# A change to a kernel

A Trainium2 kernel in raw Bass. Each change is traced through the code before it is run; then its result is given, and at the end why.

## The inputs

From the reference program:

~~~python
kernel_name = 'mk_decoder_postln_d1_seqx_r4_9bcf09'
~~~

The reference program's inputs, by name, type and shape:

~~~text
x: float32 [8, 256, 256]
ctx_1024: float32 [8, 120, 256]
L0_attn_Wq: float32 [4, 256, 256]
L0_attn_Wk: float32 [4, 256, 256]
L0_attn_Wv: float32 [4, 256, 256]
L0_attn_Wo: float32 [4, 256, 256]
L0_attn_bo: float32 [4, 256]
L0_attn_ln1_g: float32 [4, 256]
L0_attn_ln1_b: float32 [4, 256]
L0_attn_W1: float32 [4, 256, 1024]
L0_attn_b1: float32 [4, 1024]
L0_attn_W2: float32 [4, 1024, 256]
L0_attn_b2: float32 [4, 256]
L0_attn_ln2_g: float32 [4, 256]
L0_attn_ln2_b: float32 [4, 256]
L0_xattn_Wq: float32 [256, 1024]
L0_xattn_Wkv: float32 [256, 2048]
L0_xattn_Wout: float32 [1024, 256]
L0_xattn_bout: float32 [256]
L0_ffn_fc1_A: float32 [64, 256, 64]
L0_ffn_fc1_B: float32 [64, 64, 1024]
L0_ffn_fc2_A: float32 [64, 1024, 64]
L0_ffn_fc2_B: float32 [64, 64, 256]
L0_ffn_fc1_logits: float32 [64]
L0_ffn_fc2_logits: float32 [64]
~~~

## The kernel

This version passes the check below. Parts that the changes do not touch are left out, as marked.

~~~python
from contextlib import ExitStack
import concourse.bass as bass
from concourse import mybir
F32 = mybir.dt.float32
F32R = mybir.dt.float32r
BF16 = mybir.dt.bfloat16
I32 = mybir.dt.int32
ALU = mybir.AluOpType
ACT = mybir.ActivationFunctionType
AX_X = mybir.AxisListType.X
P = 128
B, T, D = 8, 256, 256
DC = D // P
DEPTH = 4
FF = 4 * D
FC = FF // P
E = 32
NH = 4
BUCKET = 64
TILES = 4
TOK = TILES * P
ITEMS = B * T // TOK
HB = E + 1
# ... lines 24 to 26 left out
NKV = 120
CB = 128
PRIMS, TOPK, RANK = 64, 32, 64
PAIRS = TOPK // 2
PASSES = ((0, 0), (1, 0), (0, 1))
def build(nc, x_in, Wq, Wk, Wv, Wo, bo, ln1_g, ln1_b, W1, b1, W2, b2, ln2_g, ln2_b,
          ctx_in, Wkv, Wout, bout, fc1_A, fc1_B, fc2_A, fc2_B, fc1_logits, fc2_logits, out):
    with ExitStack() as ctx:
        def sb(name, shape, dt=F32):
            return ctx.enter_context(nc.sbuf_tensor(name, shape, dt))
        def sem(name):
            return ctx.enter_context(nc.semaphore(name))
# ... lines 39 to 44 left out
        raw_f = sb("raw_f", [P, 2048])
        vec_a = sb("vec_a", [P, 3, D])
        vec_f = sb("vec_f", [P, 3, D])
        b1c = sb("b1c", [P, DEPTH * FC])
        b1_now = sb("b1_now", [P, FC])
        carrier = sb("carrier", [P, 3])
        b1_rows = sb("b1_rows", [DEPTH * FC, P])
        slot_mark = sb("slot_mark", [P, 2])
        loaded_mark = sb("loaded_mark", [P, ITEMS * TILES])
        ident = sb("ident", [P, P])
# ... lines 55 to 58 left out
        xt = [sb("xt1", [P, 2, DC, TOK], F32R), sb("xt2", [P, 2, DC, TOK], F32R)]
# ... lines 60 to 68 left out
        xh = [scratch[:, a:a + 1024].rearrange("p (t d) -> p t d", t=TILES) for a in (6688, 7712)]
# ... lines 70 to 84 left out
        ones64, earlier = top[:, 640:768], top[:, 768:832]
        chosen = top[:, 832:896].rearrange("p (f n) -> p f n", f=2)
        lcol, lmax, lexp, rank, lsum, lw = (sb(n, [PRIMS, 2]) for n in ("lcol", "lmax", "lexp", "rank", "lsum", "lw"))
        places_i, places = sb("places_i", [PRIMS, TOPK], I32), sb("places", [PRIMS, TOPK])
        own_i, own = sb("own_i", [PRIMS, 1], I32), sb("own", [PRIMS, 1])
        index = sb("index", [1, 2 * TOPK], I32)
        wcol = sb("wcol", [P, 2, PAIRS])
# ... lines 92 to 94 left out
        rstd = [sb("rstd1", [P, TILES]), sb("rstd2", [P, TILES])]
# ... lines 96 to 107 left out
        at = sb("at", [P, 2, DC, TOK], F32R)
# ... lines 109 to 112 left out
        def f_ht(p, i, m):
            if p % 2 == 0:
                return ht[:, i, m, :]
            if i == 0:
                part = m % 2
                return (ht_odd[:, part, :], kt[:, part, :], wo_flat[:, TOK * part:TOK * part + TOK],
                        wa_flat[:, TOK * (4 + part):TOK * (5 + part)])[m // 2]
            return at[:, m // 2, m % 2, :] if m < 4 else wa_flat[:, TOK * (m - 4):TOK * (m - 3)]
        A = ctx.enter_context(nc.psum_tensor("A", [P, 6, 512], F32))
        F = ctx.enter_context(nc.psum_tensor("F", [P, 2, 512], F32))
        x_loaded = [sem(f"x_loaded{p}") for p in range(ITEMS)]
        raw_qk_loaded, raw_tok_loaded, raw_wo_loaded = sem("raw_qk_loaded"), sem("raw_tok_loaded"), sem("raw_wo_loaded")
        raw_w1_loaded, raw_w2_loaded = sem("raw_w1_loaded"), sem("raw_w2_loaded")
        bias_loaded = [sem("bo_loaded"), sem("b2_loaded")]
        wa0_hi, wa_qk_ready = sem("wa0_hi"), sem("wa_qk_ready")
        vec_a_loaded, vec_f_loaded, b1_loaded = sem("vec_a_loaded"), sem("vec_f_loaded"), sem("b1_loaded")
        const_step, const_ready, zero_ready = sem("const_step"), sem("const_ready"), sem("zero_ready")
        wa_hi, wa_ready, wo_hi, wo_ready = sem("wa_hi"), sem("wa_ready"), sem("wo_hi"), sem("wo_ready")
        w1_hi, w1_ready, w2_hi, w2_ready = sem("w1_hi"), sem("w1_ready"), sem("w2_hi"), sem("w2_ready")
# ... lines 132 to 136 left out
        ln_ready = [sem("ln1_ready"), sem("ln2_ready")]
        biased = [sem("bo_added"), sem("b2_added")]
        xt_psum = [sem("xt1_psum"), sem("xt2_psum")]
        xt_hi = [sem("xt1_hi"), sem("xt2_hi")]
        xt_lo = [sem("xt1_lo"), sem("xt2_lo")]
        qk_psum, q_out, k_out = sem("qk_psum"), sem("q_out"), sem("k_out")
        tok_psum, tok_out = sem("tok_psum"), sem("tok_out")
        qmax_done, qsub_done, qexp_done, kexp_done = sem("qmax_done"), sem("qsub_done"), sem("qexp_done"), sem("kexp_done")
        qsum_done, qrec_done, qn_done, krelu_done, kf_done = (
            sem("qsum_done"), sem("qrec_done"), sem("qn_done"), sem("krelu_done"), sem("kf_done"))
        qnt_psum, qnt_out, ctx_psum, kcum_done, krec_done, ctxn_done, lin_psum, lin_hi, lin_lo = (
            sem("qnt_psum"), sem("qnt_out"), sem("ctx_psum"), sem("kcum_done"), sem("krec_done"),
            sem("ctxn_done"), sem("lin_psum"), sem("lin_hi"), sem("lin_lo"))
        s_psum, smax_done, exp_done = sem("s_psum"), sem("smax_done"), sem("exp_done")
        pt_psum, pt_out_act, pt_out_dve, pv_psum, prec_done, pspread_done, pnorm_psum, pnorm_out, aloc_done = (
            sem("pt_psum"), sem("pt_out_act"), sem("pt_out_dve"), sem("pv_psum"), sem("prec_done"),
            sem("pspread_done"), sem("pnorm_psum"), sem("pnorm_out"), sem("aloc_done"))
        al_hi, al_lo, wo_psum, res1 = sem("al_hi"), sem("al_lo"), sem("wo_psum"), sem("res1")
        h_psum, gelu_done, h_hi, h_lo, y_psum, res2 = (
            sem("h_psum"), sem("gelu_done"), sem("h_hi"), sem("h_lo"), sem("y_psum"), sem("res2"))
# ... lines 157 to 164 stand in the diff
        big_loaded = [sem(f"big_loaded{r}") for r in range(4)]
        small_loaded = [sem(f"small_loaded{r}") for r in range(4)]
# ... lines 167 to 177 left out
        RES2_0 = 4 * ITEMS
        def slot(p):
            return slice(TILES * p, TILES * p + TILES)
# ... lines 181 to 185 left out
        TOK_BANKS = (2, 3, 0, 1)
# ... lines 187 to 196 left out
        def load_a(sp, l, which):
            parts = (((Wq, 0, P, 0), (Wk, 0, P, P)), ((Wv, 0, D, 2 * P), (Wq, P, D, 4 * P), (Wk, P, D, 5 * P)),
                     ((Wo, 0, D, 6 * P),))[which]
            for w, lo, hi, at_col in parts:
                src = w[bass.ds(l, 1)].rearrange("a (c p) n -> p (a c) n", p=P)[:, :, lo:hi]
                sp.dma_start(raw_a[:, :, at_col:at_col + hi - lo], src).then_inc(
                    (raw_qk_loaded, raw_tok_loaded, raw_wo_loaded)[which], 16)
        def load_w1(sp, l, first=False):
            if not first:
                sp.wait_ge(w2_ready, l)
            sp.dma_start(raw_f[:, :].rearrange("p (c n) -> p c n", c=DC),
                         W1[bass.ds(l, 1)].rearrange("a (c p) n -> p (a c) n", p=P)).then_inc(raw_w1_loaded, 16)
        def load_w2(sp, l):
            sp.wait_ge(w1_ready, l + 1)
            sp.dma_start(raw_f[:, :].rearrange("p (c n) -> p c n", c=FC),
                         W2[bass.ds(l, 1)].rearrange("a (c p) n -> p (a c) n", p=P)).then_inc(raw_w2_loaded, 16)
# ... lines 213 to 219 stand in the diff
        def load_bias(sp, l, which, n=None):
            if n is not None:
                sp.wait_ge(biased[which], n + 1)
            row = (bo, b2)[which][bass.ds(l, 1)]
            sp.dma_start((vec_a, vec_f)[which][:, 2, :], row.broadcast_to([P, D])).then_inc(bias_loaded[which], 16)
# ... lines 225 to 231 stand in the diff
            for f, lg in enumerate((fc1_logits, fc2_logits)):
                sp.dma_start(lrow[:, f, :], lg.rearrange("(a n) -> a n", a=1).broadcast_to([PRIMS, PRIMS])).then_inc(logits_loaded, 16)
                sp.dma_start(lcol[:, f:f + 1], lg.rearrange("(p o) -> p o", o=1)).then_inc(logits_loaded, 16)
            def load_x(p):
                sp.dma_start(x[:, slot(p), :],
                             x_in[2 * p:2 * p + 2].rearrange("b (s p) d -> p (b s) d", p=P)).then_inc(x_loaded[p], 16)
# ... lines 238 to 247 left out
            for l in range(DEPTH - 1):
# ... lines 249 to 253 left out
                for which in range(2):
                    load_vec(sp, l + 1, which, 4 * l + 3)
                    load_bias(sp, l + 1, which, 4 * l + 3)
                load_w2(sp, l + 1)
# ... lines 258 to 264 stand in the diff
            sp.wait_ge(wo_psum, 8 * DEPTH)
            sp.dma_start(ctx_raw, ctx_in.rearrange("b t d -> t b d")).then_inc(ctx_loaded, 16)
            sp.wait_ge(wvt_psum, 4)
            sp.wait_ge(index_ready, 1)
# ... lines 269 to 272 left out
            def load_pair(f, g, r, ks, peel):
# ... lines 274 to 276 left out
                for j in range(2):
                    k = ks[2 * r + j]
                    rows = slice(RANK * j, RANK * j + RANK)
# ... lines 280 to 316 left out
        def split_lo(pool, pieces, hi_sem, ready, l):
            for k, (hi, low, src) in enumerate(pieces):
                pool.wait_ge(hi_sem, len(pieces) * l + k + 1)
                last = pool.tensor_tensor(low, src, hi.bitcast(F32), ALU.subtract)
            last.then_inc(ready, 1)
        def split(pool, pieces, hi_sem, ready, l):
            split_hi(pool, pieces, hi_sem)
            split_lo(pool, pieces, hi_sem, ready, l)
# ... lines 325 to 330 left out
        def split_wo(pool, l, n=None):
            pool.wait_ge(raw_wo_loaded, 16 * (l + 1))
            if n is not None:
                pool.wait_ge(wo_psum, 2 * n + 2)
            split(pool, [(wo[:, 0, c, :], wo[:, 1, c, :], raw_a[:, c, 768:1024]) for c in range(DC)], wo_hi, wo_ready, l)
        def split_w1(pool, l, n=None):
# ... lines 337 to 345 stand in the diff
        def split_w2_hi(pool, l, n=None):
            pool.wait_ge(raw_w2_loaded, 16 * (l + 1))
            if n is not None:
                pool.wait_ge(y_psum, 4 * n + 4)
            split_hi(pool, w2_pieces(), w2_hi)
        def split_w2_lo(pool, l):
            split_lo(pool, w2_pieces(), w2_hi, w2_ready, l)
        def pool_rstd(pool, i, n):
            pool.wait_ge(ln_var[i], n + 1)
# ... lines 355 to 361 stand in the diff
        def pool_h_lo(pool, n, m):
            pool.wait_ge(h_hi, FC * n + m + 1)
# ... lines 364 to 366 left out
        def _(pool):
# ... lines 368 to 391 left out
            pool.iota(own_i[:, :], pattern=[[0, 1]], base=0, channel_multiplier=1).then_inc(top_const, 1)
            pool.memset(ones64[:, :], 1.0).then_inc(top_const, 1)
            pool.memset(earlier[:, :], 1.0).then_inc(top_const, 1)
            pool.wait_ge(top_const, 4)
            pool.affine_select(out=earlier[:, :], in_=earlier[:, :], compare_op=ALU.is_gt, fill=0.0, base=0,
                               pattern=[[-1, PRIMS]], channel_multiplier=1).then_inc(top_const, 1)
# ... lines 398 to 412 stand in the diff
                    split_wo(pool, l + 1, n - 1)
                if p == ITEMS + 1 and attn:
# ... lines 415 to 423 stand in the diff
                    pool_rstd(pool, 0, n + 1)
                for m in range(FC) if mlp else ():
                    if m == 4 and nxt:
# ... lines 427 to 453 left out
            for p in range(ITEMS):
# ... lines 455 to 457 left out
                                       ALU.subtract).then_inc(f_h_lo, 1)
                if p:
# ... lines 460 to 467 stand in the diff
            dve.memset(carrier[:, 0:1], 0.0)
            for t in range(TILES):
# ... lines 470 to 472 left out
            dve.tensor_scalar(var[i][:, :], mv[i][:, :, 1], EPS, None, ALU.add).then_inc(ln_var[i], 1)
        def ln_scaled(dve, i, n, p, l):
            ln_moments(dve, i, n, p)
            ln_centred(dve, i, n, p, l)
        def ln_centred(dve, i, n, p, l):
            vec, loaded = ((vec_a, vec_a_loaded), (vec_f, vec_f_loaded))[i]
            dve.wait_ge(loaded, 32 * (l + 1))
            for t in range(TILES):
                last = dve.scalar_tensor_tensor(out=xh[i][:, t, :], in0=x[:, TILES * p + t, :], scalar=mv[i][:, t, 0:1],
                                                in1=vec[:, 0, :], op0=ALU.subtract, op1=ALU.mult)
            last.then_inc(ln_xhat[i], 1)
        def ln_shifted(dve, i, n):
            vec = (vec_a, vec_f)[i]
# ... lines 486 to 496 stand in the diff
            return F[:, i, :] if n == 1 else A[:, QK_BANKS[i], :]
        def dve_xt_lo(dve, i, n):
            for c in range(DC):
                dve.wait_ge(xt_hi[i], 2 * n + c + 1)
                lo(dve, xt[i][:, 1, c, :], xt_bank(i, c, n), xt[i][:, 0, c, :]).then_inc(xt_lo[i], 1)
# ... lines 502 to 511 left out
        def dve_features2(dve, n):
# ... lines 513 to 525 left out
        def dve_ctx(dve, n):
            dve.wait_ge(ctx_psum, n + 1)
            ps = A[:, 0:2, 0:3 * HB].rearrange("p b (j e) -> p b j e", j=3)
# ... lines 529 to 541 left out
        def dve_max(dve, n, b):
            dve.wait_ge(s_psum, 2 * n + b + 1)
            dve.tensor_reduce(smax[:, b, 0, :], A[:, 2:6, 0:P], AX_X, ALU.min)
            dve.tensor_reduce(smax[:, b, 1, :], A[:, 2:6, P:3 * P], AX_X, ALU.min).then_inc(smax_done, 1)
        def dve_pt(dve, n, b):
            for r in (1, 2):
                dve.wait_ge(pt_psum, 6 * n + 3 * b + r + 1)
                dve.tensor_copy(pt[b][:, r, :], A[:, PT_BANKS[b][r], :]).then_inc(pt_out_dve, 1)
# ... lines 550 to 556 left out
        def dve_al_lo(dve, n):
            dve.wait_ge(al_hi, n + 1)
            lo(dve, at[:, 1, 0, :], aloc[:, :], at[:, 0, 0, :]).then_inc(al_lo, 1)
        def dve_res1(dve, n, p):
            dve.wait_ge(biased[0], n + 1)
# ... lines 562 to 568 stand in the diff
            dve.wait_ge(y_psum, 4 * n + t + 1)
            xs = x[:, TILES * p + t, :]
            dve.tensor_tensor(xs, F[:, t % 2, 0:D], xs, ALU.add).then_inc(res2, 1)
        @block.vector
        def _(dve):
# ... lines 574 to 581 stand in the diff
                for t in range(TILES):
                    dve.memset(loaded_mark[:, TILES * p + t:TILES * p + t + 1], 0.0).then_inc(res2, 1)
            def top_start():
                dve.wait_ge(logits_loaded, 64)
                dve.wait_ge(top_const, 5)
# ... lines 587 to 594 left out
            def top_choose():
# ... lines 596 to 600 left out
                dve.tensor_reduce(rank[:, :], beats[:, :, :], AX_X, ALU.add).then_inc(top_step, 1)
                dve.wait_ge(top_step, 4)
                dve.wait_ge(top_exp, 1)
                dve.scalar_tensor_tensor(out=lexp[:, :], in0=rank[:, :], scalar=TOPK - 0.5, in1=lexp[:, :],
                                         op0=ALU.is_lt, op1=ALU.mult).then_inc(top_step, 1)
# ... lines 606 to 627 stand in the diff
            lo(dve, wa[:, 1, :, 0:2 * P], raw_a[:, :, 0:2 * P], wa[:, 0, :, 0:2 * P]).then_inc(wa_qk_ready, 1)
            dve_xt_lo(dve, 0, 0)
            for c in range(DC):
# ... lines 631 to 653 left out
            def norm_scale(q, p, tiles=range(TILES)):
                dve.wait_ge(t_rstd, q + 1)
                for t in tiles:
                    xs = x[:, bass.ds(TILES * p + t, 1), :].rearrange("p a d -> p (a d)")
# ... lines 658 to 760 left out
            def first_step():
                dve_features(dve, 0)
                dve_max(dve, 0, 0)
# ... lines 764 to 790 stand in the diff
                dve_pt(dve, 1, 0)
                dve.wait_ge(res2, 12)
                ln_scaled(dve, 0, 2, 2, 0)
                dve_pt(dve, 1, 1)
# ... lines 795 to 813 left out
            for u in range(2 * ITEMS):
# ... lines 815 to 818 left out
                xs = x[:, 2 * u:2 * u + 2, :].rearrange("p t d -> p (t d)")
# ... lines 820 to 832 left out
            def f_add(p, t):
                xs = x[:, TILES * p + t, :]
# ... lines 835 to 858 left out
        def act_xt_hi(act, i, n):
            for c in range(DC):
                act.wait_ge(xt_psum[i], 2 * n + c + 1)
                act.activation(xt[i][:, 0, c, :], xt_bank(i, c, n), ACT.Copy).then_inc(xt_hi[i], 1)
        def act_q(act, n):
            act.wait_ge(qk_psum, 2 * n + 1)
            act.activation(qT[:, :], qk_bank(n, 0), ACT.Copy).then_inc(q_out, 1)
        def act_k(act, n):
            act.wait_ge(qk_psum, 2 * n + 2)
# ... lines 868 to 874 stand in the diff
            act.wait_ge(tok_out, 4 * n + 4)
            act.activation(kexp[:, :, :], qk[:, :, P:2 * P], ACT.Exp).then_inc(kexp_done, 1)
            act.wait_ge(qsub_done, n + 1)
            act.activation(qexp[:, :, :], qexp[:, :, :], ACT.Exp).then_inc(qexp_done, 1)
        def act_qnt(act, n):
            act.wait_ge(qnt_psum, n + 1)
            act.activation(qnt[:, :], A[:, 0, :], ACT.Copy).then_inc(qnt_out, 1)
        def act_lin_hi(act, n):
            act.wait_ge(lin_psum, n + 1)
            act.activation(later_buckets(at[:, 0, 1, :]), later_buckets(A[:, 1, :]), ACT.Copy).then_inc(lin_hi, 1)
        def act_exp(act, n, b):
            act.wait_ge(smax_done, 2 * n + b + 1)
            for h in range(NH):
                for w, (a, z) in enumerate(((0, P), (P, 3 * P))):
                    last = act.activation(prob[b][:, h, a:z], A[:, 2 + h, a:z], ACT.Exp, bias=smax[:, b, w, h:h + 1],
                                          scale=-1.0, accum_out=psums[:, 2 * b + w, h:h + 1])
            last.then_inc(exp_done, 1)
        def act_pt(act, n, b):
            act.wait_ge(pt_psum, 6 * n + 3 * b + 1)
            act.activation(pt[b][:, 0, :], A[:, PT_BANKS[b][0], :], ACT.Copy).then_inc(pt_out_act, 1)
        def act_al_hi(act, n):
            act.wait_ge(aloc_done, n + 1)
            act.activation(at[:, 0, 0, :], aloc[:, :], ACT.Copy).then_inc(al_hi, 1)
        def act_pspread(act, n):
            act.wait_ge(prec_done, n + 1)
            act.activation(pnorm.rearrange("p (t h e) -> p t h e", t=TILES, h=NH),
                           precip[:, :, :].rearrange("p t (h o) -> p t h o", o=1).broadcast_to([P, TILES, NH, E]),
                           ACT.Copy).then_inc(pspread_done, 1)
        def act_pnorm(act, n):
            act.wait_ge(pnorm_psum, n + 1)
            act.activation(pnorm[:, :], A[:, 0, :], ACT.Copy).then_inc(pnorm_out, 1)
        def act_b1(act, l):
            act.activation(b1_now[:, :], b1c[:, bass.ds(l * FC, FC)], ACT.Copy).then_inc(b1_turn, 1)
            act.wait_ge(b1_turn, l + 1)
        def act_gelu(act, n, m):
            act.wait_ge(h_psum, FC * n + m + 1)
            act.wait_ge(h_lo, FC * n + m + 1)
            act.activation(hf[:, m % 2, :], F[:, m % 2, :], ACT.Gelu,
                           bias=b1_now[:, m:m + 1]).then_inc(gelu_done, 1)
            act.wait_ge(gelu_done, FC * n + m + 1)
            act.activation(ht[:, 0, m, :], hf[:, m % 2, :], ACT.Copy).then_inc(h_hi, 1)
        @block.scalar
        def _(act):
# ... lines 918 to 929 left out
            def pair_hi(f, kk, j, peel):
# ... lines 931 to 938 left out
                if f == 0:
                    act.activation(big[r][0], big_raw[:, raw, :], ACT.Copy, scale=w).then_inc(big_hi, 1)
                    act.wait_ge(at_psum, g + 1)
                    act.activation(small[r][0], A[:, 4 + r, 0:D], ACT.Copy).then_inc(small_hi, 1)
                else:
                    act.activation(small[r][0], small_raw[:, raw, :], ACT.Copy, scale=w).then_inc(small_hi, 1)
                    act.wait_ge(at_psum, g + 1)
# ... lines 946 to 958 stand in the diff
                    act_qnt(act, n)
                    act_exp(act, n, 1)
                else:
                    for k in range(4):
                        act.wait_ge(wvt_psum, k + 1)
                        act.activation(wvt[:, 2 * k:2 * k + 2, :].rearrange("p j i -> p (j i)"),
                                       A[:, WVT_BANKS[k], :], ACT.Copy).then_inc(wvt_out, 1)
# ... lines 966 to 978 stand in the diff
                    act_pnorm(act, n)
                    act_pt(act, n, 1)
# ... lines 981 to 989 left out
                if not attn:
                    pair_hi(0, 1, 1, True)
                gelu(7)
# ... lines 993 to 998 stand in the diff
                act.wait_ge(top_step, 2)
                for f in range(2):
                    last = act.activation(lexp[:, f:f + 1], lcol[:, f:f + 1], ACT.Exp, bias=lmax[:, f:f + 1])
                last.then_inc(top_exp, 1)
                act_tok(act, 0, 2)
                act_tok(act, 0, 3)
# ... lines 1005 to 1028 stand in the diff
                    step(l, p)
            step(DEPTH - 1, 2)
            step(DEPTH - 1, 3, nxt=False)
            step(DEPTH - 1, 4, attn=False, nxt=False)
# ... lines 1033 to 1038 left out
            for k in range(4):
                dst, src = w1_part(k)
# ... lines 1041 to 1050 left out
            for k in range(4):
                dst, src = w2_part(k)
                act.activation(dst(0), src, ACT.Copy).then_inc(comp_hi, 1)
            for p in range(ITEMS):
                for m in range(FC):
# ... lines 1056 to 1058 left out
                    if FC * p + m >= 2:
                        act.wait_ge(f_h_lo, FC * p + m - 1)
                    act.activation(hf[:, m % 2, :], F[:, m % 2, :], ACT.Gelu_apprx_tanh).then_inc(f_gelu, 1)
# ... lines 1062 to 1068 stand in the diff
        def product(pe, out, lhs, rhs):
            total = [(c, a, b) for c in range(DC) for a, b in PASSES]
            for k, (c, a, b) in enumerate(total):
                last = pe.matmul(out, lhs(a, c), rhs(b, c), start=k == 0, stop=k == len(total) - 1)
            return last
# ... lines 1074 to 1084 left out
        def pe_qk(pe, n, l, i):
# ... lines 1086 to 1093 left out
            product(pe, qk_bank(n, i), lambda a, c: wa[:, a, c, P * i:P * i + P],
                    lambda b, c: xt[0][:, b, c, :]).then_inc(qk_psum, 1)
        def pe_tok(pe, n, t):
            if t < 2:
                pe.wait_ge((q_out, k_out)[t], n + 1)
            if n == 0:
# ... lines 1100 to 1111 stand in the diff
            for h in range(NH):
                src = slice(BUCKET * (h % 2), BUCKET * (h % 2) + BUCKET)
# ... lines 1114 to 1124 left out
        def pe_qnt(pe, n):
            pe.wait_ge(kf_done, n + 1)
            pe.wait_ge(qn_done, n + 1)
            for t in range(TILES):
                last = pe.transpose(A[:, 0, P * t:P * t + P], qexp[:, t, :], ident[:, :])
            last.then_inc(qnt_psum, 1)
        def pe_ctx(pe, n):
# ... lines 1132 to 1143 left out
        def pe_lin(pe, n):
            for b in range(2):
                for u in range(1, 4):
                    cols = slice(b * T + u * BUCKET, b * T + (u + 1) * BUCKET)
                    for h in range(NH):
                        r = slice(E * h, E * h + E)
                        last = pe.matmul(A[r, 1, cols], ctxn[r, b, u - 1, 0:E], qnt[r, cols], start=True, stop=True)
            last.then_inc(lin_psum, 1)
        def pe_pt(pe, n, b):
            pe.wait_ge(exp_done, 2 * n + 2)
            for r in range(3):
                if b == 1 and r > 0:
                    pe.wait_ge((pt_out_act, pt_out_dve)[r - 1], (2 * n + 1, 4 * n + 1)[r - 1])
                for h in range(NH):
                    last = pe.transpose(A[:, PT_BANKS[b][r], P * h:P * h + P], prob[b][:, h, P * r:P * r + P], ident[:, :])
                last.then_inc(pt_psum, 1)
        def pe_pnorm(pe, n):
            pe.wait_ge(pspread_done, n + 1)
            for t in range(TILES):
                last = pe.transpose(A[:, 0, P * t:P * t + P], pnorm[:, P * t:P * t + P], ident[:, :])
            last.then_inc(pnorm_psum, 1)
        def pe_pv(pe, n):
# ... lines 1166 to 1174 left out
            last.then_inc(pv_psum, 1)
        def pe_wo(pe, n, l):
# ... lines 1177 to 1184 stand in the diff
        def pe_h(pe, n, m, l, first=False):
            if m == 0:
                pe.wait_ge(w1_ready, l + 1)
                first_product(pe, F[:, 0, :], lambda a, c: w1[:, a, c, 0:P],
                              lambda b, c: xt[1][:, b, c, :], 1, n).then_inc(h_psum, 1)
                return
            if m >= 2:
                pe.wait_ge(gelu_done, FC * n + m - 1)
            product(pe, F[:, m % 2, :], lambda a, c: w1[:, a, c, P * m:P * m + P],
                    lambda b, c: xt[1][:, b, c, :]).then_inc(h_psum, 1)
        def pe_y(pe, n, t, l):
# ... lines 1196 to 1203 left out
            for k, (c, a, b) in enumerate(passes):
                last = pe.matmul(F[:, t % 2, 0:D], ht[:, a, c, P * t:P * t + P], w2[:, b, c, :],
                                 start=k == 0, stop=k == len(passes) - 1)
            last.then_inc(y_psum, 1)
        @block.tensor
# ... lines 1209 to 1224 stand in the diff
                    for f in range(2):
                        last = pe.matmul(bank[:, 128 + 32 * j + 16 * f:144 + 32 * j + 16 * f], lw_wide[:, f, :],
# ... lines 1227 to 1258 stand in the diff
                for k in range(4):
                    for j in (2 * k, 2 * k + 1):
                        for c in range(DC):
# ... lines 1262 to 1313 left out
            def compose(f):
# ... lines 1315 to 1320 left out
                if f == 0:
                    pe.wait_ge(res2, RES2_0 + 16 * DEPTH)
                    turn(1, 0, 0)
                else:
# ... lines 1325 to 1345 stand in the diff
                    pe_qnt(pe, n)
                    pe_s(pe, n, 1)
                    pe.wait_ge(qnt_out, n + 1)
                    pe_ctx(pe, n)
                    y(3)
                else:
                    y(0)
                    context()
                    y(1)
# ... lines 1355 to 1374 stand in the diff
                    pe.wait_ge(wvo_out, 2)
                    turn(0, 0, 0)
# ... lines 1377 to 1388 left out
                if nxt:
                    pe_qk(pe, n + 1, lx, 0)
                    pe_qk(pe, n + 1, lx, 1)
# ... lines 1392 to 1398 stand in the diff
            step(DEPTH - 1, 2)
            step(DEPTH - 1, 3, nxt=False)
            step(DEPTH - 1, 4, attn=False, nxt=False)
# ... lines 1402 to 1420 left out
            for u in range(2 * ITEMS):
# ... lines 1422 to 1425 left out
                for t in range(2):
                    for c in range(DC):
                        rows = ctxt[:, c, u, :] if t == 0 else ctxt[:, c, u, NKV:NKV + 1].broadcast_to([P, P])
# ... lines 1429 to 1487 left out
~~~

## The check

Each version is built for the chip and then run in the instruction-level simulator with its race detector on. The run must end, and the outputs must be finite and agree with the reference within bounds. A version can fail by a data race, a semaphore race, a deadlock, NaN or inf, wrong values, a read of memory that it has not written, or a refusal by the build. The simulator fills memory that was never written with NaN and refuses most reads of bytes that still belong to an earlier tile. The race detector takes semaphore waits and drains, with what follows from them, as order. Queue order serves between TensorE's matmuls and transposes, except in the row-tile case below; on another engine it does not order a compute instruction's write after an earlier compute instruction's read, whatever the distance. It also counts as data races, when nothing orders them, two engines on one PSUM bank and 32-partition quadrant, reads included; two matmuls from different row tiles of one tiling mode into one bank and quadrant; and two Pool instructions in which different Q7 cores both read or both write the same 16 partitions, the cores being counted from each operand's start partition. A wait on an engine's compute instruction covers its earlier compute instructions. Most reads of SBUF or PSUM bytes last written under another tensor's name are refused, padding included.

## Change 1, to the kernel above

~~~diff
--- before.py
+++ after.py
@@ -157,8 +157,8 @@
         top_wcol_psum = sem("top_wcol_psum")
         b1_turn = sem("b1_turn")
         stored, b1_psum, b1_ready = sem("stored"), sem("b1_psum"), sem("b1_ready")
-        logits_loaded, top_const, top_step, top_exp, top_sum, top_w, top_idx, top_wcol, index_ready = (
-            sem(n) for n in ("logits_loaded", "top_const", "top_step", "top_exp", "top_sum", "top_w", "top_idx",
+        logits_loaded, top_const, top_step, top_exp, top_w, top_idx, top_wcol, index_ready = (
+            sem(n) for n in ("logits_loaded", "top_const", "top_step", "top_exp", "top_w", "top_idx",
                              "top_wcol", "index_ready"))
         x0_loaded, wv_loaded, wout_loaded, ctx_loaded, bout_loaded = (
             sem(n) for n in ("x0_loaded", "wv_loaded", "wout_loaded", "ctx_loaded", "bout_loaded"))
@@ -213,7 +213,7 @@
         def load_vec(sp, l, which, n=None):
             dst, src, loaded = ((vec_a, (ln1_g, ln1_b), vec_a_loaded), (vec_f, (ln2_g, ln2_b), vec_f_loaded))[which]
             if n is not None:
-                sp.wait_ge(ln_ready[which], n + 1)
+                sp.wait_ge(ln_ready[which], TILES * (n + 1))
             for i, s in enumerate(src):
                 row = s[bass.ds(l, 1)]
                 sp.dma_start(dst[:, i, :], row.broadcast_to([P, D])).then_inc(loaded, 16)
@@ -225,7 +225,8 @@
         block = ctx.enter_context(nc.Block())
         @block.sync
         def _(sp):
-            sp.dma_start(x[:, slot(0), :], x_in[0:2].rearrange("b (s p) d -> p (b s) d", p=P)).then_inc(x_loaded[0], 16)
+            for b in range(2):
+                sp.dma_start(x[:, 2 * b:2 * b + 2, :], x_in[b].rearrange("(s p) d -> p s d", p=P)).then_inc(x_loaded[0], 16)
             load_vec(sp, 0, 0)
             load_a(sp, 0, 0)
             load_a(sp, 0, 1)
@@ -258,7 +259,7 @@
             sp.wait_ge(wo_ready, DEPTH)
             sp.dma_start(wout_raw, Wout.rearrange("(j p) n -> p j n", p=P)).then_inc(wout_loaded, 16)
             sp.wait_ge(biased[0], 4 * DEPTH)
-            sp.wait_ge(ln_ready[0], 4 * DEPTH)
+            sp.wait_ge(ln_ready[0], TILES * ITEMS * DEPTH)
             sp.dma_start(vec_a[:, 0, :], bout.rearrange("(a n) -> a n", a=1).broadcast_to([P, D])).then_inc(bout_loaded, 16)
             sp.wait_ge(w2_ready, DEPTH)
             sp.dma_start(wv_raw, Wkv.rearrange("(c p) n -> p c n", p=P)[:, :, 1024:2048]).then_inc(wv_loaded, 16)
@@ -337,9 +338,10 @@
             pool.wait_ge(raw_w1_loaded, 16 * (l + 1))
             if n is not None:
                 pool.wait_ge(h_psum, FC * n + FC)
+            split(pool, w1_pieces(), w1_hi, w1_ready, l)
+        def w1_pieces():
             hi, low = (w1[:, i].rearrange("p c n -> p (c n)") for i in range(2))
-            split(pool, [(hi[:, a:a + TOK], low[:, a:a + TOK], raw_f[:, a:a + TOK]) for a in range(0, 2048, TOK)],
-                  w1_hi, w1_ready, l)
+            return [(hi[:, a:a + TOK], low[:, a:a + TOK], raw_f[:, a:a + TOK]) for a in range(0, 2048, TOK)]
         def w2_pieces():
             hi, low = (w2[:, i].rearrange("p c n -> p (c n)") for i in range(2))
             return [(hi[:, a:a + TOK], low[:, a:a + TOK], raw_f[:, a:a + TOK]) for a in range(0, 2048, TOK)]
@@ -355,7 +357,7 @@
             pool.tensor_tensor(rstd[i][:, :], var[i][:, :], minus_half[:, :], ALU.pow).then_inc(ln_rstd[i], 1)
         def pool_bias(pool, i, n, p):
             vec = (vec_a, vec_f)[i]
-            pool.wait_ge(ln_ready[i], n + 1)
+            pool.wait_ge(ln_ready[i], TILES * (n + 1))
             pool.wait_ge(bias_loaded[i], 16 * (n // ITEMS + 1))
             pool.tensor_tensor(x[:, slot(p), :], x[:, slot(p), :], vec[:, 2:3, :].broadcast_to([P, TILES, D]),
                                ALU.add).then_inc(biased[i], 1)
@@ -398,15 +400,17 @@
             pool_rstd(pool, 0, 1)
             pool.wait_ge(zero_ready, 1)
             pool.wait_ge(top_const, 5)
-            pool.wait_ge(qn_done, 1)
+            pool.wait_ge(top_step, 6)
+            split_wo(pool, 0)
+            split_lo(pool, w1_pieces(), w1_hi, w1_ready, 0)
             pool_bias(pool, 0, 0, 0)
-            split_wo(pool, 0)
             pool_bias(pool, 0, 1, 1)
-            split_w1(pool, 0)
             def step(l, p, attn=True, nxt=True, mlp=True, out=True):
                 n = ITEMS * l + p
                 if mlp:
                     pool_rstd(pool, 1, n - 1)
+                if not out:
+                    split_w2_lo(pool, 0)
                 if p == ITEMS - 1 and attn and nxt:
                     split_wa(pool, l + 1, n)
                 if p == ITEMS and attn:
@@ -415,9 +419,6 @@
                     split_w1(pool, l + 1, n - 2)
                 if mlp:
                     pool_bias(pool, 1, n - 1, (p - 1) % ITEMS)
-                if mlp and not out:
-                    split_w2_hi(pool, 0)
-                    split_w2_lo(pool, 0)
                 if p == ITEMS + 1 and attn:
                     split_w2_hi(pool, l + 1, n - 2)
                 if nxt:
@@ -460,8 +461,10 @@
                     inverse_std(2 * ITEMS + p - 1)
             for b in range(2):
                 inverse_std(3 * ITEMS - 1 + b, slice(2 * b, 2 * b + 2))
-        def ln_moments(dve, i, n, p):
+        def ln_moments(dve, i, n, p, first=False):
             for t in range(TILES):
+                if first and t % 2 == 0:
+                    dve.wait_ge(x_loaded[0], 16 + 8 * t)
                 last = dve.bn_stats(stats[i][:, t, :], x[:, TILES * p + t, :])
             last.then_inc(ln_stats[i], 1)
             dve.wait_ge(ln_stats[i], n + 1)
@@ -486,11 +489,14 @@
             dve.wait_ge(ln_rstd[i], n + 1)
             dve.wait_ge(ln_xhat[i], n + 1)
             for t in range(TILES):
-                last = dve.scalar_tensor_tensor(out=xh[i][:, t, :], in0=xh[i][:, t, :], scalar=rstd[i][:, t:t + 1],
-                                                in1=vec[:, 1, :], op0=ALU.mult, op1=ALU.add)
-            last.then_inc(ln_ready[i], 1)
+                dve.scalar_tensor_tensor(out=xh[i][:, t, :], in0=xh[i][:, t, :], scalar=rstd[i][:, t:t + 1],
+                                         in1=vec[:, 1, :], op0=ALU.mult, op1=ALU.add).then_inc(ln_ready[i], 1)
         def lo(dve, dst, src, hi):
             return dve.tensor_tensor(dst, src, hi.bitcast(F32), ALU.subtract)
+        def tok_bank(n, t):
+            return F[:, t, :] if n == 1 and t < 2 else A[:, t - 2 if n == 1 else TOK_BANKS[t], :]
+        def wo_bank(n, s):
+            return F[:, s, :] if n == 0 else A[:, 4 + s, :]
         def xt_bank(i, c, n=None):
             return F[:, c, :] if i == 1 or n == 1 else A[:, 4 + c, :]
         def qk_bank(n, i):
@@ -562,7 +568,7 @@
             for s in range(2):
                 dve.wait_ge(wo_psum, 2 * n + s + 1)
                 xs = x[:, TILES * p + 2 * s:TILES * p + 2 * s + 2, :].rearrange("p t d -> p (t d)")
-                dve.tensor_tensor(xs, A[:, 4 + s, :], xs, ALU.add).then_inc(res1, 1)
+                dve.tensor_tensor(xs, wo_bank(n, s), xs, ALU.add).then_inc(res1, 1)
         def dve_res2(dve, n, p, t):
             if t == 0:
                 dve.wait_ge(biased[1], n + 1)
@@ -574,8 +580,8 @@
             for i in range(2):
                 last = dve.memset(at[:, i, 1, :].bitcast(F32), 0.0)
             last.then_inc(zero_ready, 1)
-            dve.wait_ge(x_loaded[0], 16)
-            ln_scaled(dve, 0, 0, 0, 0)
+            ln_moments(dve, 0, 0, 0, True)
+            ln_centred(dve, 0, 0, 0, 0)
             ln_shifted(dve, 0, 0)
             def mark_loaded(p):
                 dve.wait_ge(x_loaded[p], 16)
@@ -606,22 +612,21 @@
                 for f in range(2):
                     last = dve.tensor_scalar(chosen[:, f, :], places[:, :], rank[:, f:f + 1], None, ALU.is_equal)
                 last.then_inc(top_step, 1)
-                dve.wait_ge(top_sum, 1)
-                dve.reciprocal(lsum[:, :], F[0:PRIMS, 1, 0:2]).then_inc(top_step, 1)
+            def top_weigh():
+                dve.wait_ge(top_idx, 1)
+                dve.reciprocal(lsum[:, :], A[0:PRIMS, 0, 0:2]).then_inc(top_step, 1)
+                dve.tensor_copy(index[:, :], A[0:1, 0, 64:64 + 2 * TOPK]).then_inc(index_ready, 1)
                 dve.wait_ge(top_step, 7)
                 dve.tensor_tensor(lw[:, :], lexp[:, :], lsum[:, :], ALU.mult).then_inc(top_step, 1)
                 dve.wait_ge(top_step, 8)
                 for f in range(2):
                     last = dve.tensor_scalar(lw_wide[:, f, :], ones64[:, :], lw[:, f:f + 1], None, ALU.mult)
                 last.then_inc(top_w, 1)
-            def top_index():
-                dve.wait_ge(top_idx, 1)
-                dve.tensor_copy(index[:, :], F[0:1, 1, 64:64 + 2 * TOPK]).then_inc(index_ready, 1)
             def top_columns():
                 dve.wait_ge(top_wcol_psum, 1)
                 for j in range(2):
                     rows = slice(RANK * j, RANK * j + RANK)
-                    last = dve.tensor_copy(wcol[rows, :, :], F[rows, 1, 128 + 32 * j:160 + 32 * j].rearrange(
+                    last = dve.tensor_copy(wcol[rows, :, :], A[rows, 0, 128 + 32 * j:160 + 32 * j].rearrange(
                         "p (f k) -> p f k", f=2))
                 last.then_inc(top_wcol, 1)
             dve.wait_ge(wa0_hi, 1)
@@ -764,27 +769,27 @@
                 dve_xt_lo(dve, 0, 1)
                 dve_features2(dve, 0)
                 dve_max(dve, 0, 1)
+                top_choose()
                 dve_ctx(dve, 0)
-                top_choose()
+                top_weigh()
                 dve_prec(dve, 0)
+                top_columns()
+                dve_pt(dve, 0, 0)
                 dve_lin_lo(dve, 0)
-                dve_pt(dve, 0, 0)
                 dve_pt(dve, 0, 1)
-                top_index()
                 dve_aloc(dve, 0)
                 dve_al_lo(dve, 0)
             def second_step():
                 dve_features(dve, 1)
+                dve_max(dve, 1, 0)
+                dve_features2(dve, 1)
                 dve_res1(dve, 0, 0)
                 dve.wait_ge(res1, 2)
                 ln_moments(dve, 1, 0, 0)
-                dve_max(dve, 1, 0)
-                dve_features2(dve, 1)
+                dve_max(dve, 1, 1)
+                dve_ctx(dve, 1)
                 ln_centred(dve, 1, 0, 0, 0)
-                dve_max(dve, 1, 1)
                 ln_shifted(dve, 1, 0)
-                dve_ctx(dve, 1)
-                top_columns()
                 dve_prec(dve, 1)
                 dve_xt_lo(dve, 1, 0)
                 dve_lin_lo(dve, 1)
@@ -868,7 +873,9 @@
             act.activation(kT[:, :], qk_bank(n, 1), ACT.Copy, scale=-SCALE).then_inc(k_out, 1)
         def act_tok(act, n, t):
             act.wait_ge(tok_psum, 4 * n + t + 1)
-            ps = A[:, TOK_BANKS[t], :]
+            if n == 1 and t == 0:
+                act.wait_ge(pv_psum, 1)
+            ps = tok_bank(n, t)
             act.activation(v8[:, t, :, 0:E], ps[:, 0:2 * P].rearrange("p (h e) -> p h e", e=E), ACT.Copy)
             act.activation(qk[:, t, :], ps[:, 2 * P:4 * P], ACT.Copy).then_inc(tok_out, 1)
         def act_features(act, n):
@@ -946,13 +953,13 @@
                     for s in range(2):
                         last = act.activation(big[r][0][:, 512 * s:512 * s + 512], (F, A)[r][:, 4 * r + s, :], ACT.Copy)
                     last.then_inc(big_hi, 1)
-            def step(l, p, attn=True, nxt=True, mlp=True, tok=True):
+            def step(l, p, attn=True, nxt=True):
                 n = ITEMS * l + p
                 def gelu(*chunks):
-                    for m in chunks if mlp else ():
+                    for m in chunks:
                         act_gelu(act, n - 1, m)
                 if attn:
-                    for t in range(TILES) if tok else ():
+                    for t in range(TILES):
                         act_tok(act, n, t)
                     act_features(act, n)
                     act_exp(act, n, 0)
@@ -966,13 +973,12 @@
                     for c in range(DC):
                         act.wait_ge(wvo_psum, c + 1)
                         act.activation(wvo[:, c, :], A[:, 4 + c, 0:D], ACT.Copy).then_inc(wvo_out, 1)
-                if mlp:
-                    act_xt_hi(act, 1, n - 1)
+                act_xt_hi(act, 1, n - 1)
                 if attn:
                     act_lin_hi(act, n)
                     act_pspread(act, n)
                     act_pt(act, n, 0)
-                if mlp and p % ITEMS == 1:
+                if p % ITEMS == 1:
                     act_b1(act, l + p // ITEMS)
                 gelu(0, 1)
                 if attn:
@@ -993,6 +999,9 @@
                 if nxt:
                     act_q(act, n + 1)
                     act_k(act, n + 1)
+            def weight_hi(pieces, hi_sem):
+                for hi, low, src in pieces:
+                    act.activation(hi, src, ACT.Copy).then_inc(hi_sem, 1)
             def first_step():
                 act_tok(act, 0, 0)
                 act_tok(act, 0, 1)
@@ -1005,24 +1014,56 @@
                 act_features(act, 0)
                 act_xt_hi(act, 0, 1)
                 act_exp(act, 0, 0)
-                act_qnt(act, 0)
+                act.wait_ge(b1_psum, 1)
+                act.activation(b1c[:, :], A[:, 0, 0:DEPTH * FC], ACT.Copy).then_inc(b1_ready, 1)
+                act.wait_ge(raw_w1_loaded, 16)
+                weight_hi(w1_pieces()[0:1], w1_hi)
                 act.wait_ge(s_psum, 2)
                 act_q(act, 1)
+                act_qnt(act, 0)
+                weight_hi(w1_pieces()[1:2], w1_hi)
+                act_exp(act, 0, 1)
                 act_k(act, 1)
-                act_exp(act, 0, 1)
-                act_lin_hi(act, 0)
                 act_pspread(act, 0)
                 act_pt(act, 0, 0)
-                act.wait_ge(b1_psum, 1)
-                act.activation(b1c[:, :], F[:, 0, 0:DEPTH * FC], ACT.Copy).then_inc(b1_ready, 1)
+                act_lin_hi(act, 0)
+                weight_hi(w1_pieces()[2:3], w1_hi)
+                act_pt(act, 0, 1)
+                weight_hi(w1_pieces()[3:4], w1_hi)
+                act_pnorm(act, 0)
+                act_tok(act, 1, 0)
+                act_tok(act, 1, 1)
+                act_al_hi(act, 0)
+                act_tok(act, 1, 2)
+                act_tok(act, 1, 3)
+            def second_step():
+                act_features(act, 1)
+                act_exp(act, 1, 0)
+                act_qnt(act, 1)
+                act.wait_ge(raw_w2_loaded, 16)
+                weight_hi(w2_pieces(), w2_hi)
+                act_exp(act, 1, 1)
+                act_lin_hi(act, 1)
+                act_xt_hi(act, 1, 0)
+                act_pspread(act, 1)
+                act_pt(act, 1, 0)
                 act.wait_ge(b1_ready, 1)
-                act_pnorm(act, 0)
-                act_pt(act, 0, 1)
-                act_al_hi(act, 0)
-                for t in range(TILES):
-                    act_tok(act, 1, t)
+                act_b1(act, 0)
+                for m in (0, 1):
+                    act_gelu(act, 0, m)
+                act_pnorm(act, 1)
+                act_pt(act, 1, 1)
+                for m in (2, 3, 4):
+                    act_gelu(act, 0, m)
+                act_al_hi(act, 1)
+                act_gelu(act, 0, 5)
+                act_xt_hi(act, 0, 2)
+                act_gelu(act, 0, 6)
+                act_gelu(act, 0, 7)
+                act_q(act, 2)
+                act_k(act, 2)
             first_step()
-            step(0, 1, tok=False)
+            second_step()
             act.wait_ge(top_wcol, 1)
             for l in range(DEPTH - 1):
                 for p in range(2, ITEMS + 2):
@@ -1062,7 +1103,7 @@
         def pe_xt(pe, i, n, chunks=range(DC)):
             for c in chunks:
                 if c == 0:
-                    pe.wait_ge(ln_ready[i], n + 1)
+                    pe.wait_ge(ln_ready[i], TILES * (n + 1))
                 for t in range(TILES):
                     last = pe.transpose(xt_bank(i, c, n)[:, P * t:P * t + P], xh[i][:, t, P * c:P * c + P], ident[:, :])
                 last.then_inc(xt_psum[i], 1)
@@ -1100,12 +1141,13 @@
                 pe.wait_ge(wa_ready, 1)
             if n == 1 and t >= 2:
                 pe.wait_ge((pnorm_out, aloc_done)[t - 2], 1)
-            product(pe, A[:, TOK_BANKS[t], :], lambda a, c: xt[0][:, a, c, P * t:P * t + P],
+            product(pe, tok_bank(n, t), lambda a, c: xt[0][:, a, c, P * t:P * t + P],
                     lambda b, c: wa[:, b, c, 2 * P:6 * P]).then_inc(tok_psum, 1)
         def pe_s(pe, n, b):
             if b == 0:
-                pe.wait_ge(tok_out, 4 * n + 2)
-                if type(n) is not int or n > 0:
+                if n != 1:
+                    pe.wait_ge(tok_out, 4 * n + 2)
+                if n > 1:
                     pe.wait_ge(res1, 2 * n)
             else:
                 pe.wait_ge(exp_done, 2 * n + 1)
@@ -1177,8 +1219,10 @@
             pe.wait_ge(al_lo, n + 1)
             pe.wait_ge(lin_lo, n + 1)
             pe.wait_ge(wo_ready, l + 1)
+            if n == 0:
+                pe.wait_ge(tok_out, 6)
             for t in range(TILES):
-                last = product(pe, A[:, 4 + t // 2, D * (t % 2):D * (t % 2) + D], lambda a, c: at[:, a, c, P * t:P * t + P],
+                last = product(pe, wo_bank(n, t // 2)[:, D * (t % 2):D * (t % 2) + D], lambda a, c: at[:, a, c, P * t:P * t + P],
                                lambda b, c: wo[:, b, c, :])
                 if t % 2:
                     last.then_inc(wo_psum, 1)
@@ -1209,16 +1253,21 @@
         def _(pe):
             pe.wait_ge(const_ready, 1)
             pe.wait_ge(zero_ready, 1)
+            def first_xt():
+                for t in range(TILES):
+                    pe.wait_ge(ln_ready[0], t + 1)
+                    for c in range(DC):
+                        last = pe.transpose(xt_bank(0, c)[:, P * t:P * t + P], xh[0][:, t, P * c:P * c + P], ident[:, :])
+                        if t == TILES - 1:
+                            last.then_inc(xt_psum[0], 1)
             def top_k():
-                bank = F[:, 1, :]
-                pe.wait_ge(k_out, 2)
-                pe.wait_ge(top_step, 5)
-                pe.matmul(bank[0:PRIMS, 0:2], ones64[:, 0:PRIMS], lexp[:, :], start=True, stop=True).then_inc(top_sum, 1)
-                pe.wait_ge(top_step, 7)
+                bank = A[:, 0, :]
+                pe.wait_ge(top_step, 6)
+                pe.matmul(bank[0:PRIMS, 0:2], ones64[:, 0:PRIMS], lexp[:, :], start=True, stop=True)
                 both = chosen[:, :, :].rearrange("i f k -> i (f k)")
                 pe.matmul(bank[0:1, 64:64 + 2 * TOPK], own[:, :], both, start=True, stop=True).then_inc(top_idx, 1)
             def top_columns():
-                bank = F[:, 1, :]
+                bank = A[:, 0, :]
                 pe.wait_ge(top_w, 1)
                 pe.wait_ge(index_ready, 1)
                 for j in range(2):
@@ -1227,32 +1276,62 @@
                                          chosen[:, f, :].rearrange("i (k j) -> i j k", j=2)[:, j, :], start=True, stop=True)
                 last.then_inc(top_wcol_psum, 1)
             def first_step():
-                pe_xt(pe, 0, 0)
+                first_xt()
                 for i in range(2):
                     pe_qk(pe, 0, 0, i)
                 for t in range(TILES):
                     pe_tok(pe, 0, t)
                 pe_s(pe, 0, 0)
                 pe_xt(pe, 0, 1)
-                for i in range(2):
-                    pe_qk(pe, 1, 0, i)
+                pe.wait_ge(tok_out, 3)
+                pe.wait_ge(b1_loaded, 16)
+                pe.transpose(A[:, 0, 0:DEPTH * FC], b1_rows[:, :], ident[0:DEPTH * FC, 0:DEPTH * FC]).then_inc(b1_psum, 1)
+                pe_qk(pe, 1, 0, 0)
+                pe_s(pe, 0, 1)
+                pe.wait_ge(b1_ready, 1)
                 pe_qnt(pe, 0)
-                pe_s(pe, 0, 1)
+                pe_qk(pe, 1, 0, 1)
                 pe.wait_ge(qnt_out, 1)
                 pe_ctx(pe, 0)
                 pe.wait_ge(ctxn_done, 1)
                 pe_lin(pe, 0)
                 top_k()
-                pe.wait_ge(q_out, 2)
-                pe.wait_ge(b1_loaded, 16)
-                pe.transpose(F[:, 0, 0:DEPTH * FC], b1_rows[:, :], ident[0:DEPTH * FC, 0:DEPTH * FC]).then_inc(b1_psum, 1)
+                pe_tok(pe, 1, 0)
+                top_columns()
                 pe_pt(pe, 0, 0)
+                pe.wait_ge(top_wcol, 1)
                 pe_pnorm(pe, 0)
                 pe_pt(pe, 0, 1)
+                pe_tok(pe, 1, 1)
                 pe_pv(pe, 0)
-                for t in range(TILES):
-                    pe_tok(pe, 1, t)
+                pe_tok(pe, 1, 2)
+                pe_tok(pe, 1, 3)
+                pe_s(pe, 1, 0)
                 pe_wo(pe, 0, 0)
+            def second_step():
+                pe_qnt(pe, 1)
+                pe_s(pe, 1, 1)
+                pe.wait_ge(qnt_out, 2)
+                pe_ctx(pe, 1)
+                pe.wait_ge(ctxn_done, 2)
+                pe_lin(pe, 1)
+                pe_xt(pe, 1, 0)
+                pe_pt(pe, 1, 0)
+                for m in range(2):
+                    pe_h(pe, 0, m, 0)
+                pe_pnorm(pe, 1)
+                pe_pt(pe, 1, 1)
+                for m in range(2, 4):
+                    pe_h(pe, 0, m, 0)
+                pe_pv(pe, 1)
+                for m in range(4, 6):
+                    pe_h(pe, 0, m, 0)
+                pe_xt(pe, 0, 2)
+                for m in range(6, 8):
+                    pe_h(pe, 0, m, 0)
+                for i in range(2):
+                    pe_qk(pe, 2, 0, i)
+                pe_wo(pe, 1, 0)
             def context():
                 pe.wait_ge(wv_loaded, 16)
                 pe.wait_ge(res1, 8 * DEPTH)
@@ -1325,21 +1404,18 @@
                     pe.wait_ge(big_lo, 2 * PAIRS - 1)
                     f_xt(0)
                 multiply(f, PAIRS - 1, PAIRS - 1, False, True)
-            def step(l, p, attn=True, nxt=True, mlp=True, out=True, tok=True):
+            def step(l, p, attn=True, nxt=True):
                 n = ITEMS * l + p
                 la, lm, lx = (l + j // ITEMS for j in (p, p - 1, p + 1))
                 def h(*chunks):
-                    for m in chunks if mlp else ():
+                    for m in chunks:
                         pe_h(pe, n - 1, m, lm)
                 def y(t):
-                    if out:
-                        pe_y(pe, n - 2, t, l)
-                if attn:
-                    for t in range(TILES) if tok else ():
+                    pe_y(pe, n - 2, t, l)
+                if attn:
+                    for t in range(TILES):
                         pe_tok(pe, n, t)
                     pe_s(pe, n, 0)
-                    if not tok:
-                        top_columns()
                     y(0)
                     y(1)
                     y(2)
@@ -1355,20 +1431,13 @@
                     value_output()
                     y(2)
                     y(3)
-                if mlp:
-                    if not tok:
-                        pe.wait_ge(b1_ready, 1)
-                        pe.wait_ge(top_wcol, 1)
-                    if out:
-                        pe.wait_ge(res2, RES2_0 + 4 * (n - 1) - 1)
-                    pe_xt(pe, 1, n - 1, (0,))
+                pe.wait_ge(res2, RES2_0 + 4 * (n - 1) - 1)
+                pe_xt(pe, 1, n - 1, (0,))
                 if attn:
                     pe.wait_ge(ctxn_done, n + 1)
                     pe_lin(pe, n)
-                if mlp:
-                    if out:
-                        pe.wait_ge(res2, RES2_0 + 4 * (n - 1))
-                    pe_xt(pe, 1, n - 1, (1,))
+                pe.wait_ge(res2, RES2_0 + 4 * (n - 1))
+                pe_xt(pe, 1, n - 1, (1,))
                 if attn:
                     pe_pt(pe, n, 0)
                 else:
@@ -1392,7 +1461,7 @@
                 if attn:
                     pe_wo(pe, n, la)
             first_step()
-            step(0, 1, out=False, tok=False)
+            second_step()
             for l in range(DEPTH - 1):
                 for p in range(2, ITEMS + 2):
                     step(l, p)
~~~

### Trace

1. Hunks in order.
- Semaphores: `top_sum` goes.
- `load_vec`, `pool_bias`, `pe_xt` and the SP wait for bout scale `ln_ready` by TILES; `ln_shifted` now increments once per tile.
- SP: the item 0 load becomes two DMAs, halves `x[:, 0:2]` and `x[:, 2:4]`, both on `x_loaded[0]`.
- Pool: `w1_pieces` split out; `qn_done` wait becomes `top_step` 6; layer 0 w1/w2 high parts leave Pool.
- DVE: `ln_moments(first)` waits on `x_loaded[0]` at 16, then 32; `tok_bank` and `wo_bank` appear; top-k moves from F bank 1 to A bank 0; first and second steps are reordered.
- ACT: `weight_hi`, a b1 copy from A bank 0, a new `second_step`, and a `pv_psum` wait in `act_tok`.
- PE: `first_xt`, b1 transpose into A0, item 1 tokens in F0, F1, A0, A1, item 0 Wo in F, new `second_step`, waits dropped in `pe_s`.

2. Per-tile `ln_ready`. For n=0 it reaches 1, 2, 3, 4; `pe_xt` for n=1 waits 8, and the bout load waits 4·4·4=64, the total over 16 norms. `first_xt` waits t+1 for tile t and transposes both chunks of that tile; only t=3 increments `xt_psum[0]`, once for c=0 and once for c=1, matching `2 * n + c + 1`. All increments come from DVE in order. These counts agree.

3. Item 0 load. SP issues, with no wait between, `x_in[0]` into tiles 0–1 and `x_in[1]` into tiles 2–3, each `.then_inc(x_loaded[0], 16)`. DVE runs `dve.wait_ge(x_loaded[0], 16 + 8 * t)` at t=0 (value 16) and t=2 (value 32). At 32 everything has arrived, so tiles 2 and 3 are sound. At 16, is it the first DMA that has arrived?

4. The Trainium skill's DMA page says that a DMA's 16 counts come from engines that finish independently, that completion is not first-in first-out per issuing engine, and that with two DMAs in flight on one semaphore an intermediate total does not show which bytes landed. Value 16 can be made of the second DMA's 16, or of some from each. Nothing printed between the two `dma_start` calls makes the second wait for the first. So `bn_stats` of `x[:, 0, :]` after the wait at 16 is not tied to the DMA that writes it. This wait can be met by different increments. The before version had a single DMA and waited for its full 16, so the ambiguity is new.

5. Could another semaphore carry the order? Before `ln_moments(dve, 0, 0, 0, True)`, the printed DVE lines are memsets and `zero_ready`; neither involves SP's load. Other semaphores shared by several DMAs and visible here are waited on at the full sum: `loaded` at 32·(l+1) for two rows, `logits_loaded` at 64 for four. Only `x_loaded[0]` is waited on part-way with both transfers in flight. The finding stands.

6. w1 high parts on ACT. Four `weight_hi` calls give `w1_hi` 1 to 4 after `raw_w1_loaded` 16; Pool's `split_lo` waits 1 to 4, then `w1_ready` becomes 1. ACT's fourth piece follows `act_pt(act, 0, 1)`, which does not need Pool's w1. Pool's `top_step` 6 comes from `top_choose`, ahead of `dve_ctx`. No cycle. w2: SP's `load_w2` needs `w1_ready` 1, ACT waits `raw_w2_loaded` 16, and Pool's `split_w2_lo` waits `w2_hi` 4. It runs after `pool_rstd(pool, 1, 0)`, which needs DVE's `ln_moments(dve, 1, 0, 0)`, which needs item 0's Wo and `biased[0]`. Wo needs `wo_ready`, set earlier on Pool. This closes too.

7. A bank 0 in `first_step`. Item 0 token 2 uses it (`TOK_BANKS[2]` is 0); PE waits `tok_out` 3, then transposes b1. ACT copies and raises `b1_ready`; PE waits for it before `pe_qnt`. `qnt_out` 1 precedes `pe_ctx`, and `ctxn_done` 1 precedes `top_k`. DVE's copies end in `index_ready`, after the reciprocal; `top_columns` on PE waits `index_ready` and `top_w`. `top_wcol` 1 precedes `pe_pnorm`, and `pnorm_out` 1 precedes `pe_tok(1, 2)`. Each reader has a wait behind it. PT_BANKS is left out, so `pe_pt(pe, 0, 0)` beside A0 is not checked here.

8. F banks. `pe_tok(1, 0)` waits `q_out` 2 and `pe_tok(1, 1)` waits `k_out` 2, which frees F0 and F1 of item 1's q and k. `pe_wo(0)` into F waits `tok_out` 6, which is two item 1 tokens beyond item 0's four. `pe_xt(1, 0)` waits `ln_ready[1]` 4, which follows `dve_res1` reading F through `wo_bank(0, s)`. Later items return to A4 and A5 in both writer and reader.

9. Deadlock over `pv_psum`: ACT stops at `act_tok(1, 0)` until `pe_pv(0)`, but `act_pt(0, 1)` and `act_pnorm(0)` precede it on ACT, and PE's `pe_tok(1, 1)` needs only `k_out` 2, already raised. PE's `pe_tok(1, 3)` waits `aloc_done` 1 from DVE, which does not need ACT's later tokens. `pe_s(1, 0)` without its `tok_out` wait no longer meets item 1 tokens in A2 or A3, since those moved. `top_step` runs to 8: `lexp` 5, `chosen` 6, reciprocal 7, `lw` 8, matching the waits.

10. Second step: `pe_h` for m=0..7, and `act_gelu` in the same order, with b1 copied by `act_b1(act, 0)` after `b1_ready`. PE issues `pe_h` 0 and 1 before `pe_pnorm(1)`, and ACT gelus 0 and 1 before `act_pnorm(1)`. That matches. Several waits inside `pe_pv` and `first_product` are left out and are not guessed at.

11. Weighing: the bank moves and the new ACT splits close in the printed waits. One fault is left, at the very start: the wait at 16 on `x_loaded[0]` with two unordered DMAs adding 16 each. It could also be reported as a data race on x tiles 0–1, but its form is a wait that different increments can satisfy. The forecast is a semaphore race; the remaining doubt is whether the detector treats two DMAs of one queue as ordered.

Verdict before the run: it fails with a semaphore race (chance of passing: 17 in 100).

### Result

The version failed with a semaphore race.

~~~text
SemaphoreRace: DVE (I-1450) waits for semaphore $100 x_loaded0 >= 16, which can be met by SP (I-52) (incremented it to 16) and also by SP (I-53) (incremented it to 32): on hardware the wait may pass after either.
~~~

## Trying a fix

Steps 3 and 4 found it: DVE I-1450 is the wait for `x_loaded0` >= 16, and SP I-52 and I-53 are the two half loads. Each half needs its own semaphore, waited for at its full 16; this keeps the early start.

~~~diff
--- before.py
+++ after.py
@@ -157,4 +157,5 @@
         top_wcol_psum = sem("top_wcol_psum")
         b1_turn = sem("b1_turn")
+        x_half_loaded = sem("x_half_loaded")
         stored, b1_psum, b1_ready = sem("stored"), sem("b1_psum"), sem("b1_ready")
         logits_loaded, top_const, top_step, top_exp, top_w, top_idx, top_wcol, index_ready = (
@@ -227,5 +228,6 @@
         def _(sp):
             for b in range(2):
-                sp.dma_start(x[:, 2 * b:2 * b + 2, :], x_in[b].rearrange("(s p) d -> p s d", p=P)).then_inc(x_loaded[0], 16)
+                sp.dma_start(x[:, 2 * b:2 * b + 2, :], x_in[b].rearrange("(s p) d -> p s d", p=P)).then_inc(
+                    (x_loaded[0], x_half_loaded)[b], 16)
             load_vec(sp, 0, 0)
             load_a(sp, 0, 0)
@@ -465,5 +467,5 @@
             for t in range(TILES):
                 if first and t % 2 == 0:
-                    dve.wait_ge(x_loaded[0], 16 + 8 * t)
+                    dve.wait_ge((x_loaded[0], x_half_loaded)[t // 2], 16)
                 last = dve.bn_stats(stats[i][:, t, :], x[:, TILES * p + t, :])
             last.then_inc(ln_stats[i], 1)
~~~

Each wait now counts one DMA alone, so 16 means that its half has landed. Later users of x follow `ln_ready`, which comes after both waits. The new semaphore takes the place of the removed `top_sum`, so the number is that of the passing kernel. A left-out wait on `x_loaded[0]` at 16 would still pass, though it would cover only half the item. The larger risk is a PSUM or ordering fault in the reordered steps that the first message hid. Chance of passing: 82 in 100.

The patched version passed the check.

The run confirms the cause: with one semaphore per half and each wait at its full 16, the check passes, though the patched version was not run on a chip. The patch cures the fault and gives up nothing of the early start. The forecast's "Later users of x follow `ln_ready`" is false for `ln_centred`, which reads x before `ln_ready` rises; it is still behind both load waits. Whether a left-out line waits on `x_loaded[0]` is not printed, so the remark on such a wait stays a condition.

## Why change 1 failed

The deciding rule is in the message and in the Trainium skill's DMA page: the engines of a DMA finish independently, and two DMAs in flight on one semaphore can fill a count before the first has landed. A chip could therefore be harmed too, with stale data in the first layer norm's statistics (not run). Before the change, item 0 had one load, so the wait at 16 took its full count.

The trace in hindsight. The forecast was right and by the true cause. Steps 3 and 4 decided it, and both hold. The doubt left in step 11, whether two DMAs of one queue count as ordered, is settled by the message: their increments do not. Step 7 left PT_BANKS and step 10 left waits of `pe_pv` and `first_product` open, as not printed; the patched version keeps those lines and passes.

To carry over. When one load is split into two DMAs on one semaphore so that a consumer can start on the first half, check whether the partial count can be met by the second DMA. If nothing orders the second DMA after the first one's full count or after the consumer's wait, only the full sum, or a semaphore per half, ties the wait to the data.
